# A change to a kernel

A Trainium2 kernel in raw Bass. Each change is traced through the code before it is run; then its result is given, and at the end why.

## The inputs

The reference program's inputs, by name, type and shape:

~~~text
x: float32 [4, 128, 64, 64]
L0_conv_g_w: float32 [64, 128]
L0_conv_g_b: float32 [64]
L0_conv_theta_w: float32 [64, 128]
L0_conv_theta_b: float32 [64]
L0_conv_phi_w: float32 [64, 128]
L0_conv_phi_b: float32 [64]
L0_conv_W_w: float32 [128, 64]
L0_conv_W_b: float32 [128]
L1_conv_Wq: float32 [128, 128]
L1_conv_bq: float32 [128]
L1_conv_Wk: float32 [128, 128]
L1_conv_bk: float32 [128]
L1_conv_Wv: float32 [128, 128]
L1_conv_bv: float32 [128]
~~~

## The kernel

This version passes the check below. Parts that the changes do not touch are left out, as marked.

~~~python
from contextlib import ExitStack
import concourse.bass as bass
from concourse import mybir
ALU = mybir.AluOpType
ACT = mybir.ActivationFunctionType
AX = mybir.AxisListType
F32 = mybir.dt.float32
F32R = mybir.dt.float32r
P = 128
QB = 512
KT = 128
TPG = 2
GC = TPG * QB
SUB = QB // P
P_BUFS = 8
# ... lines 16 to 19 left out
LAG = 3
# ... lines 21 to 39 left out
PHI_AT, G_AT = (11, 9), (13, 12)
OPEN_PHI_AT, OPEN_G_AT = 2, 4
K_AT, V_AT = 11, 11
MOVES_AT = ({6: 0, 8: 1, 10: 2, 12: 3, 14: 4}, {1: 5, 3: 6, 5: 7})
NEXT_Q_AT, NEXT_Q_AT_PAIRS = 14, 15
DIAG_AT = 14
ROW_AT = 15
K_LO_AT = 12
# ... lines 48 to 54 stand in the diff
SENT = tuple(range(4, 16))
ZERO_AT = 14
class Stage:
    def __init__(self, t, layer, b, keys, prev=None, prev_nth=None, prev_b=None, prepares=None, made=None,
                 made_keys=None, prepared_before=None, nxt=None, opening=False, late_values=False):
        self.t, self.layer, self.b, self.keys = t, layer, b, keys
        self.prev, self.prev_nth, self.prev_b = prev, prev_nth, prev_b
        self.prepares, self.made, self.made_keys = prepares, made, made_keys
        self.prepared_before, self.nxt = prepared_before, nxt
        self.opening, self.late_values = opening, late_values
class Step:
    def __init__(self, stage, i, i_known, blocks):
        self.stage, self.layer, self.b, self.i, self.i_known = stage, stage.layer, stage.b, i, i_known
        self.parity = i_known % 2
        self.g = stage.t * blocks + i
        self.nth = self.b * blocks + i
# ... lines 71 to 75 left out
        last = i_known == blocks - 1
# ... lines 77 to 80 left out
        self.ends = self.nxt is None
        self.joins = self.layer == 1 and self.prev == 1 and len(WHOLE[self.b]) == 1
# ... lines 83 to 92 left out
CONST_PARTS = (("wt_theta", P), ("wt_phi", P), ("wt_g", P // 2), ("vec", 8), ("g_bias", 2),
               ("wt_out", P), ("wt_q", P), ("wk", P), ("wt_v", P), ("idt", P))
FIRST_CONSTS = 5
def build(nc, x, consts, out):
    B, C, N = x.shape
    IC = P // 2
    assert C == P and 2 * IC == P and N % (2 * QB) == 0
    BLOCKS = N // QB
    TILES = N // KT
    GROUPS = TILES // TPG
    PIECES = SUB * BLOCKS
    PAIRS = PIECES // 2
    HALF = QB // 2
    assert all(GROUPS == len(a) and sum(a) == PIECES for a in PIECES_AT)
    assert BLOCKS == 8 and LAG == 3 and GROUPS == 2 * P_BUFS
    assert all(sum(len(a) for a in places) == PAIRS for places in (PAIRS_AT, PAIRS_BEHIND_1))
    ADDS = len(ADDED_0)
    assert sorted((SEED_0,) + SENT_0 + ADDED_0) == list(range(GROUPS))
    TPC = QB // KT
    SCALES = (1.0, float(C) ** -0.5)
    X_PARTS = 4
    pieces = [(t, c) for c in range(BLOCKS) for t in range(SUB)]
    pairs = [(t, c) for c in range(BLOCKS // 2) for t in range(SUB)]
    with ExitStack() as ctx:
        def sb(name, shape, dt=F32):
            return ctx.enter_context(nc.sbuf_tensor(name, shape, dt))
        def sem(name):
            return ctx.enter_context(nc.semaphore(name))
        mid = nc.dram_tensor("mid", [B, C, N], F32, kind="Internal").ap()
        scores = ctx.enter_context(nc.psum_tensor("scores", [P, 2, GC], F32))
        rough = ctx.enter_context(nc.psum_tensor("rough", [P, GC], F32))
        acc_out = ctx.enter_context(nc.psum_tensor("acc_out", [P, 2, QB], F32))
        query_max = rough[:, 0:SUB]
# ... lines 126 to 132 left out
        v_vals = sb("v_vals", [P, QB])
        v_hi = sb("v_hi", [P, BLOCKS - 1, QB], F32R)
        v_lo = sb("v_lo", [P, BLOCKS - 1, QB], F32R)
        p_lo = sb("p_lo", [P, len(HI_SLOTS), GC], F32R)
# ... lines 137 to 142 left out
        whole = sb("whole", [P, QB])
        probs_at = nc.sbuf_base
        probs = sb("probs", [P, P_BUFS, GC])
        sb("p_hi_tail", [P, len(HI_SLOTS) - SHARED_BUFS, GC], F32R)
        p_hi = nc.alloc_sbuf_tensor_at("p_hi", [P, len(HI_SLOTS), GC], F32R,
                                       offset=probs_at + (P_BUFS - SHARED_BUFS) * GC * 4)
        diag = sb("diag", [P, 2, QB], F32R)
        piece_max = sb("piece_max", [P, SUB, BLOCKS])
        sums_at = nc.sbuf_base
        sums = sb("sums", [P, GC])
        qry_pad = nc.alloc_sbuf_tensor_at("qry_pad", [P, TPG, QB], F32R, offset=sums_at)
        sent_sums = sb("sent_sums", [P, TPG, GC])
        shift_rows = sb("shift_rows", [P, 2, QB], F32R)
        share = sb("share", [P, KT], F32R)
        total = sb("total", [P, QB])
        o_sb = sb("o_sb", [P, QB])
        rparts = sb("rparts", [P, 2, SUB], F32R)
        rdiag = sb("rdiag", [P, 2, QB], F32R)
        result = sb("result", [P, QB])
        const_sb = sb("const_sb", [P, sum(w for _, w in CONST_PARTS)])
# ... lines 163 to 168 left out
        wt_q, wk, wt_v, idt = part["wt_q"], part["wk"], part["wt_v"], part["idt"]
# ... lines 170 to 174 left out
        def first_image(c):
            return probs[:, 0:4].rearrange("p a (h c) -> p (a h) c", c=QB)[:, c]
# ... lines 177 to 209 left out
        s_whole = sem("s_whole")
        s_plus = sem("s_plus")
        s_copied = sem("s_copied")
        s_sent_0 = sem("s_sent_layer_0")
        s_used = sem("s_used")
        s_y = sem("s_y")
        s_fold = sem("s_fold")
        s_seed = sem("s_seed")
# ... lines 218 to 223 stand in the diff
        s_rdiag = sem("s_rdiag")
        s_rden = sem("s_rden")
        s_wy = sem("s_wy")
        s_norm = sem("s_norm")
        s_done = sem("s_done")
        s_mid = sem("s_mid")
        s_stored = sem("s_stored")
        def cols(t, i, n=QB):
            return t[:, bass.ds(i * n, n)] if not isinstance(i, int) else t[:, i * n:(i + 1) * n]
# ... lines 233 to 236 left out
        def held(c):
            return cols((g_vals, hold)[c // 4], c % 4)
        def rd(ap):
            return ap.bitcast(F32)
# ... lines 241 to 245 left out
        def run_all(eng, block):
# ... lines 247 to 250 left out
            for b in range(B - 2):
# ... lines 252 to 257 left out
            run_stage(eng, Stage(2 * B - 2, 1, B - 2, keys=0, prev=0, prev_nth=(B - 1) * BLOCKS + last, prev_b=B - 1,
                                 prepares="late", made=B - 1, made_keys=1, prepared_before="kv",
                                 nxt=(1, B - 1, 1)), block)
            run_stage(eng, Stage(2 * B - 1, 1, B - 1, keys=1, prev=1, prev_nth=(B - 2) * BLOCKS + last, prev_b=B - 2,
                                 late_values=True), block)
        def slot(st, s):
            return (st.groups_before + s) % SHARP_BUFS if st.layer else SLOTS_0[s % P_BUFS]
        def hi_part(s):
            return p_hi[:, HI_SLOTS[s % len(HI_SLOTS)]]
        def used(g, s):
            return g * GROUPS + s + 1 + P_BUFS
        def added(nth, s):
            return nth * ADDS + max(ADDED_0.index(s), 1) + P_BUFS
        def joined(nth):
            return nth * ADDS + ADDS + P_BUFS
        def sent_0(nth, s):
            return 16 * (nth * len(SENT_0) + SENT_0.index(s) + 1)
# ... lines 275 to 283 left out
        def sent(nth, s):
            return 16 * (nth * len(SENT) // TPG + (s - SENT[0]) // TPG + 1)
        def v_lows(b, c):
            return sum(BLOCKS - split_none(n) for n in range(b)) + c + 1 - (split_none(b) and c > WHOLE_CHUNK)
        def split_none(b):
            return len(WHOLE[b]) == TPG
        def v_parts(b, c):
            if c == WHOLE_CHUNK:
                return v_half[:, 0], v_half[:, 1]
            return v_hi[:, v_chunk(c)], v_lo[:, v_chunk(c)]
        def split_columns(c, src):
            return src[:, 0:HALF] if c == WHOLE_CHUNK else src
        def by_transfer(nth):
            return len(WHOLE[nth // BLOCKS]) == 1 and nth % BLOCKS != BLOCKS - 1
        def joins(nth, kind):
            return sum(by_transfer(n) == kind for n in range(nth + 1))
        def v_chunk(c):
            return c - (c > WHOLE_CHUNK)
        def whole_of(g, s):
            return g * GROUPS + s + 3
        def summed(eng, nth, s):
            if s < 2 * SEEDS:
                eng.wait_ge(s_seed, seeded(nth, s))
            else:
                eng.wait_ge(s_sent[s % TPG], sent(nth, s))
        def probs_free_0(eng, st, s):
# ... lines 310 to 314 left out
                summed_0(eng, st.prev_nth, s + P_BUFS)
            elif st.prev == 1 and s < SHARP_BUFS:
                eng.wait_ge(s_p_lo, halved(st.prev_nth, GROUPS - SHARP_BUFS + s))
                summed(eng, st.prev_nth, GROUPS - SHARP_BUFS + s)
            elif st.prev == 1:
                eng.wait_ge(s_used, used(st.g - 1, s + P_BUFS))
        def probs_free_1(eng, st, s):
            if s >= SHARP_BUFS or st.prev == 1:
# ... lines 323 to 329 stand in the diff
                summed(eng, nth, last)
            else:
                last = P_BUFS + SLOTS_0.index(s)
                eng.wait_ge(s_used, used(st.g - 1, last))
                summed_0(eng, st.prev_nth, last)
        def moved_of(g):
            t, i = divmod(g, BLOCKS)
            if layer_of(t) == 1 or t >= 1 and i == BLOCKS - 1:
                return ()
            return MOVED_FIRST if t >= 2 and i == 0 else MOVED
        def moved_until(g, s):
            return sum(len(moved_of(n)) for n in range(g)) + moved_of(g).index(s) + 1
        def shifted(nth, s):
            return nth * GROUPS + s + 1
        def fold(eng, layer, g, nth):
            if layer == 0:
                eng.wait_ge(s_plus, added(nth, GROUPS - 1))
                eng.wait_ge(s_sent_0, sent_0(nth, SENT_0[-1]))
                eng.tensor_tensor(sums[:], sums[:], sent_sums[:, 0], ALU.add).then_inc(s_plus, 1)
                eng.wait_ge(s_plus, joined(nth))
                halves = sums[:, 0:QB], sums[:, QB:GC]
            else:
                if by_transfer(nth):
                    eng.wait_ge(s_moved_sums, 16 * joins(nth, True))
                else:
                    eng.wait_ge(s_sent[0], sent(nth, GROUPS - 2))
                    eng.wait_ge(s_sent[1], sent(nth, GROUPS - 1))
                    eng.tensor_tensor(sent_sums[:, 0], sent_sums[:, 0], sent_sums[:, 1], ALU.add).then_inc(s_join, 1)
                    eng.wait_ge(s_join, joins(nth, False))
                halves = sent_sums[:, 0, 0:QB], sent_sums[:, 0, QB:GC]
            eng.wait_ge(s_den, g + 1)
            eng.tensor_tensor(total[:], *halves, ALU.add).then_inc(s_fold, 1)
        def add(eng, st, s):
            if s in ADDED_0[1:]:
                eng.wait_ge(s_whole, whole_of(st.g, s))
            if s == ADDED_0[1]:
                if st.prev == 0:
                    eng.wait_ge(s_fold, st.g)
                elif st.prev == 1:
                    eng.wait_ge(s_rough, rough_until(st.g))
                eng.tensor_tensor(sums[:], probs[:, slot(st, ADDED_0[0])], probs[:, slot(st, s)],
                                  ALU.add).then_inc(s_plus, 1)
# ... lines 372 to 380 stand in the diff
            return ((), (), ()) if not st.by_pair else PAIRS_BEHIND_1 if st.prev == 1 else PAIRS_AT
        def pieces_at(st):
            return [0] * GROUPS if not st.by_piece else PIECES_AT[2 if st.padded else st.layer]
        def before(st):
            return st.prev, st.g - 1, st.prev_nth, 1 - st.parity
        def two_banks(m):
            return cols(rough, m % 2)
        rough_pair = rough[:].rearrange("p (h c) -> p h c", c=QB)
        pair_banks = (rough_pair, acc_out[:])
        def half(h):
            return slice(h * IC, (h + 1) * IC)
        def tiles_of_half(src, h):
            return src.rearrange("p (a h k) -> p a h k", h=TPG, k=KT)[:, :, h]
        def layer_of(t):
            return 0 if t < 2 else 1 if t == 2 * B - 1 else 1 - t % 2
        def rough_until(g):
            return sum((PAIRS, PIECES)[layer_of(n // BLOCKS) or padded_queries(n)] for n in range(g + 1))
        def padded_queries(g):
            t, i = divmod(g, BLOCKS)
            return layer_of(t) == 0 and t >= 2 and i == 0
        def pads_until(g):
            return TPG * sum(padded_queries(n) for n in range(g + 1))
        block = ctx.enter_context(nc.Block())
        @block.sync
        def _(sp):
            early = sum(w for _, w in CONST_PARTS[:FIRST_CONSTS])
            sp.dma_start(const_sb[:, 0:early], consts[:, 0:early]).then_inc(s_const, 16)
            for k in range(X_PARTS):
                sp.dma_start(probs[:, k], cols(x[0], k, GC)).then_inc(s_x0[k], 16)
                if k == 1:
                    sp.dma_start(const_sb[:, early:], consts[:, early:]).then_inc(s_late_const, 16)
            def load_q(g, layer, b, i):
# ... lines 413 to 416 left out
                sp.dma_start(x_q[:], cols(image((x, mid)[layer], b), i)).then_inc(s_xq, 16)
            def load_residual(g, layer, b, i):
                sp.wait_ge(s_done, g + 2)
                settle(sp)
                sp.dma_start(x_res[:], cols(image((x, mid)[layer], b), i)).then_inc(s_xres, 16)
            def store_mid(b, i):
                settle(sp)
                sp.dma_start(cols(image(mid, b), i), mid_new[:]).then_inc(s_mid, 16)
            def store_out(b, i):
                settle(sp)
                sp.dma_start(cols(image(out, b), i), result[:]).then_inc(s_stored, 16)
            def load_kv(st, layer, c):
# ... lines 429 to 431 left out
                sp.dma_start(x_kv[:], cols(image((x, mid)[layer], st.stage.made), c)).then_inc(s_xkv, 16)
# ... lines 433 to 457 left out
            def copy_probs(st):
                sp.wait_ge(s_whole, whole_of(st.g, SEED_0))
                if st.prev == 0:
                    sp.wait_ge(s_plus, joined(st.prev_nth))
                elif st.prev == 1:
                    sp.wait_ge(s_fold, st.g)
                settle(sp)
                sp.dma_start(sent_sums[:, 0], probs[:, slot(st, SEED_0)]).then_inc(s_copied, 16)
# ... lines 466 to 483 left out
            sp.wait_ge(s_done, 2 * B * BLOCKS + 2)
            store_out(B - 1, BLOCKS - 1)
            sp.wait_ge(s_stored, 16 * B * BLOCKS + 16)
            sp.wait_ge(s_mid, 16 * B * BLOCKS + 32)
        @block.tensor
        def _(pe):
            mm = nc.tensor.matmul
            def project(place, w, src, done):
                mm(place, w, src, start=True, stop=True).then_inc(done, 1)
            def project_halves(place, src):
                for h in range(TPG):
                    last = mm(place[half(h), 0:HALF].rearrange("p (a k) -> p a k", k=KT), wt_phi[:, half(h)],
                              tiles_of_half(src, h), start=True, stop=True)
                last.then_inc(p_phi, 1)
            def project_keys(place, w, src, done):
                width = w.shape[1]
                for k in range(TPC):
                    last = mm(place[:, k * width:(k + 1) * width], src[:, k * KT:(k + 1) * KT], w,
# ... lines 502 to 506 left out
            def rough_piece(keys, parity, piece, place):
                t, c = piece
                mm(place, qry_a[:, parity, t * P:(t + 1) * P], cols(keys, c), start=True, stop=True).then_inc(s_rough, 1)
            def padded_piece(keys, piece, place):
                t, c = piece
                mm(place, qry_pad[:, c % TPG, t * P:(t + 1) * P], cols(keys, c // TPG), start=True,
                   stop=True).then_inc(s_rough, 1)
            def rough_of_pair(keys, parity, pair, places):
                t, c = pair
                for h in range(TPG):
                    last = mm(places[:, h], qry_a[half(h), parity, t * P:(t + 1) * P], cols(keys, c)[half(h)],
                              start=True, stop=True)
                last.then_inc(s_rough, 1)
            def shift_row(g, parity):
                pe.wait_ge(s_diag, g + 1)
                pe.wait_ge(s_done, g + 1)
                mm(acc_out[:, parity], ones_r[:], diag[:, parity], start=True, stop=True).then_inc(s_row, 1)
            def score_group(st, s, between=None):
                if st.layer == 1 and s >= 2:
                    pe.wait_ge(s_shifted, shifted(st.nth, s - 2))
                elif s < 2 and st.prev == 1:
                    pe.wait_ge(s_shifted, shifted(st.prev_nth, GROUPS + s - 2))
                elif s - 2 in st.moved:
                    pe.wait_ge(s_moved, moved_until(st.g, s - 2))
                elif s < 2 and st.prev == 0 and GROUPS + s - 2 in moved_of(st.g - 1):
                    pe.wait_ge(s_moved, moved_until(st.g - 1, GROUPS + s - 2))
                else:
                    pe.wait_ge(s_whole, whole_of(st.g, s - 2))
# ... lines 535 to 537 left out
                if st.layer == 0:
                    k = slice(s * KT, (s + 1) * KT)
# ... lines 540 to 542 left out
                    for n, (keys, qry) in enumerate(products):
# ... lines 544 to 549 left out
                        for h in range(TPG):
                            last = mm(scores[:, s % 2, h * QB:(h + 1) * QB], keys[half(h)], qry[half(h)],
# ... lines 552 to 556 left out
                for h in range(TPG):
                    k = slice((s * TPG + h) * KT, (s * TPG + h + 1) * KT)
# ... lines 559 to 561 left out
                    mm(place, hi[:, k], qa, start=True, stop=False)
                    mm(place, lo[:, k], qa, start=False, stop=False)
                    if s == 0 and h == 0:
                        pe.wait_ge(l_q, g + 1)
                    last = mm(place, hi[:, k], qb, start=False, stop=True)
                last.then_inc(s_scores, 1)
            def halved_values(b, first_block, g, nth, parity, s):
                if s == 0:
                    pe.wait_ge(s_done, g + 1)
                    pe.wait_ge(s_row_sb, g + 1)
                if first_block:
                    pe.wait_ge(l_v, v_lows(b, s // TPG))
                pe.wait_ge(s_p_lo, halved(nth, s))
                for h in range(TPG):
                    k = slice((s % TPG * TPG + h) * KT, (s % TPG * TPG + h + 1) * KT)
                    hi, lo = (part[:, k] for part in v_parts(b, s // TPG))
                    at = slice(h * QB, (h + 1) * QB)
                    tile = s * TPG + h
                    mm(acc_out[:, parity], hi, hi_part(s)[:, at], start=tile == 0, stop=False)
                    mm(acc_out[:, parity], hi, p_lo[:, s % len(HI_SLOTS), at], start=False, stop=False)
                    last = mm(acc_out[:, parity], lo, hi_part(s)[:, at], start=False, stop=tile == TILES - 1)
                last.then_inc(s_used, 1)
            def value_batch(vals, g, parity, first):
                if first == 0:
                    pe.wait_ge(s_done, g + 1)
                    pe.wait_ge(s_row_sb, g + 1)
                for s in range(first, first + BATCH):
                    pe.wait_ge(s_whole, whole_of(g, s))
                    for h in range(TPG):
                        p = probs[:, SLOTS_0[s % P_BUFS], h * QB:(h + 1) * QB]
                        last = mm(acc_out[h * IC:(h + 1) * IC, parity], cols(vals, s * TPG + h, IC), p,
                                  start=s == 0, stop=s == GROUPS - 1)
# ... lines 594 to 603 stand in the diff
                    halved_values(st.prev_b, False, st.g - 1, st.prev_nth, 1 - st.parity, GROUPS + s - LAG)
# ... lines 605 to 611 stand in the diff
                elif s >= LAG and st.layer == 1:
                    halved_values(st.b, st.opens, st.g, st.nth, st.parity, s - LAG)
                if s > BATCH and s % BATCH == BATCH_AT and st.layer == 0:
                    value_batch(g_first if st.stage.opening else g_vals, st.g, st.parity, s - BATCH - BATCH_AT)
            def denominators(g, parity):
                pe.wait_ge(s_y, g + 1)
                pe.wait_ge(s_fold, g + 1)
                for t in range(SUB):
# ... lines 620 to 628 stand in the diff
                mm(acc_out[:, parity], wt_out, o_sb[:], start=True, stop=True).then_inc(s_wy, 1)
            def small_products():
                pe.wait_ge(s_late_const, 16)
                mm(rough[:, QB:QB + 2], wk, ones[:, 0:2], start=True, stop=True)
                mm(rough[:, QB + 2:QB + 4], wt_out, g_bias, start=True, stop=True).then_inc(s_small, 1)
            def busy(n):
                for _ in range(n):
                    mm(scores[:, 0, 0:QB], ones[:], total[:], start=True, stop=True)
# ... lines 637 to 642 left out
            def first_g(c):
                if c >= 2:
                    pe.wait_ge(h_g, c - 1)
                project_keys(scores[:, c % 2, QB:GC], wt_phi_g, first_image(c), p_g)
# ... lines 647 to 681 left out
            def block_program(st):
                at = pieces_at(st)
                mid, before_values, behind_values = pairs_at(st)
                free_bank = acc_out[:, 1 - st.parity]
                stage = st.stage
                m = 0
                def piece():
# ... lines 689 to 694 left out
                    if m == 0 and st.padded:
                        pe.wait_ge(s_zero, pads_until(st.g + 1) // TPG)
                        pe.wait_ge(h_pad, pads_until(st.g + 1))
                    if t == 0 and st.padded:
                        pe.wait_ge(h_phi, st.nxt_b * BLOCKS + c // TPG * TPG + 2)
# ... lines 700 to 727 left out
                for s in range(GROUPS):
# ... lines 729 to 744 left out
                    def row():
                        if stage.prepares == "kv":
                            pe.wait_ge(h_v, stage.made * BLOCKS + st.i + 1)
                            if st.i != WHOLE_CHUNK or not split_none(stage.made):
# ... lines 749 to 769 left out
                    if s == rden_at(st) and st.prev is not None:
                        reciprocal_rows(st.g - 1, 1 - st.parity)
# ... lines 772 to 784 left out
                    if s == V_AT and stage.prepares in ("kv", "late"):
                        pe.wait_ge(s_xkv, 16 * st.g + 16)
                        pe.wait_ge(s_done, st.g + 2)
                        project_keys(free_bank, wt_v, x_kv[:], p_v)
                    if s in behind_values:
                        pair()
                    if s == NEXT_Q_AT and st.next_q and not st.by_pair:
                        pe.wait_ge(s_reduced, rough_until(st.g + 1) + 1)
# ... lines 793 to 801 stand in the diff
            def copy(dst, src, bias=None, scale=1.0):
                if bias is None:
                    return nc.scalar.activation(dst, src, ACT.Copy)
                return nc.scalar.activation(dst, src, ACT.Identity, bias=bias, scale=scale)
            def scaled(dst, src, scale):
                return nc.scalar.activation(dst, src, ACT.Copy, scale=scale)
            def take_q_hi(g, layer, parity, src):
                act.wait_ge(p_q, g + 1)
                copy(qry_a[:, parity], src, (TH_B, Q_B)[layer]).then_inc(h_q, 1)
            def pad_q(g, parity):
                act.wait_ge(s_zero, pads_until(g) // TPG)
                act.wait_ge(h_q, g + 1)
                for h in range(TPG):
                    copy(qry_pad[half(h), h], rd(qry_a[half(h), parity])).then_inc(h_pad, 1)
            def take_phi(n, keys, c, src, buf):
                act.wait_ge(p_phi, n + 1)
                copy(buf[:, 0:HALF], src[:, 0:HALF], PHI_B)
                copy(cols(keys_a[keys], c, HALF), src[:, 0:HALF], PHI_B).then_inc(h_phi, 1)
            def take_g(n, vals, c, src):
                act.wait_ge(p_g, n + 1)
                copy(cols(vals, c, TPC * IC), src[:, 0:TPC * IC]).then_inc(h_g, 1)
            def make_k(n, keys, c, src):
                act.wait_ge(l_k, n + 1)
                copy(cols(keys_a[keys], c), src, K_B, K_S).then_inc(s_k_hi, 1)
                copy(whole[:], src, K_B, K_S).then_inc(h_k, 1)
            def take_v(n, c, src):
                act.wait_ge(p_v, n + 1)
                if c == WHOLE_CHUNK and not split_none(n // BLOCKS):
                    copy(v_vals[:, HALF:QB], src[:, HALF:QB])
                    copy(v_half[:, 0], src[:, 0:HALF]).then_inc(h_v, 1)
                else:
                    copy(v_vals[:] if c == WHOLE_CHUNK else v_hi[:, v_chunk(c)], src).then_inc(h_v, 1)
            def hold_v(n, c, src):
                act.wait_ge(p_v, n + 1)
                copy(held(c), src).then_inc(h_hold, 1)
            def move_v(g, c):
                act.wait_ge(s_used, used(g, TPG * c + 1))
                act.wait_ge(h_hold, c + 1)
                copy(v_vals[:] if c == WHOLE_CHUNK else v_hi[:, v_chunk(c)], held(c)).then_inc(h_v, 1)
            def shift_to_row(g, parity):
                act.wait_ge(s_row, g + 1)
                copy(shift_rows[:, parity], acc_out[:, parity]).then_inc(s_row_sb, 1)
            def reciprocal_diag(g, part):
                act.wait_ge(s_rparts, 2 * g + part + 1)
                for t in range(SUB):
                    last = scaled(rdiag[:, part, t * P:(t + 1) * P], idt, rd(rparts[:, part, t:t + 1]))
                last.then_inc(s_rdiag, 1)
            def take_output(g, parity):
                act.wait_ge(s_used, (g + 1) * GROUPS + P_BUFS)
                act.wait_ge(s_done, g + 2)
                copy(o_sb[:], acc_out[:, parity]).then_inc(s_y, 1)
# ... lines 853 to 859 stand in the diff
                        act.wait_ge(s_plus, added(st.prev_nth, GROUPS - SHARED_BUFS + HI_SLOTS[s % ahead]))
                    nc.scalar.activation(hi_part(s), place, ACT.Exp, scale=SCALES[1])
                nc.scalar.activation(place, place, ACT.Exp, scale=SCALES[1]).then_inc(s_whole, 1)
            def probs_moved(st, s):
                act.wait_ge(s_moved, moved_until(st.g, s))
                place = probs[:, slot(st, s)]
                nc.scalar.activation(place, place, ACT.Exp, scale=SCALES[0]).then_inc(s_whole, 1)
            def probs_direct(st, s):
                act.wait_ge(s_scores, st.g * GROUPS + s + 1)
                probs_free_0(act, st, s)
                nc.scalar.activation(probs[:, slot(st, s)], scores[:, s % 2], ACT.Exp,
                                     scale=SCALES[0]).then_inc(s_whole, 1)
# ... lines 872 to 875 left out
            for kind, n in (("phi", 0), ("phi", 1)) + BEHIND_FIRST:
                if kind == "phi":
                    if n >= 2:
                        act.wait_ge(l_phi, n)
                    take_phi(n, 0, n, scores[:, n % 2, 0:QB], (whole, x_kv)[n % 2])
                elif kind == "g":
                    act.wait_ge(p_g, n + 1)
                    copy(cols(g_first, n, TPC * IC).rearrange("p (a k) -> p a k", k=IC),
                         scores[:, n % 2, QB:GC].rearrange("p (a k) -> p a k", k=P)[:, :, IC:P]).then_inc(h_g, 1)
# ... lines 885 to 887 left out
            def block_program(st):
                free_bank = acc_out[:, 1 - st.parity]
                stage = st.stage
                def prepare_phi(c, s, phi_at, g_at):
                    n = stage.made * BLOCKS + c
                    if s == phi_at + 1:
# ... lines 894 to 896 left out
                        take_phi(n, stage.made_keys, c, free_bank, whole)
# ... lines 898 to 905 left out
                for s in range(GROUPS):
# ... lines 907 to 911 left out
                    if s in st.moved and (s < GROUPS - 2 or not st.by_pair):
# ... lines 913 to 915 left out
                    if s == GROUPS - 1 and st.next_q:
                        act.wait_ge(s_scores, (st.g + 1) * GROUPS)
# ... lines 918 to 920 left out
                    if st.by_pair and s == GROUPS - 1:
# ... lines 922 to 926 left out
                    if s in (DEN_AT + 1, DEN_AT + 2) and st.prev is not None:
                        reciprocal_diag(st.g - 1, s - DEN_AT - 1)
# ... lines 929 to 934 left out
                    if s == V_AT + 1 and stage.prepares == "kv":
                        take_v(stage.made * BLOCKS + st.i, st.i, free_bank)
                    if s == V_AT + 1 and stage.prepares == "late":
                        hold_v(stage.made * BLOCKS + st.i, st.i, free_bank)
                    if stage.prepares == "late" and st.new_keys and s in MOVES_AT[0]:
                        move_v(st.g, MOVES_AT[0][s])
                    if stage.late_values and st.opens and s in MOVES_AT[1]:
                        move_v(st.g - 1, MOVES_AT[1][s])
# ... lines 943 to 949 stand in the diff
            def reduce_piece(n, piece, src):
                t, c = piece
                dve.wait_ge(s_rough, n + 1)
                nc.vector.reduce_max(piece_max[:, t, c:c + 1], src, AX.X).then_inc(s_reduced, 1)
            def reduce_pair(n, pair, src):
                t, c = pair
                dve.wait_ge(s_rough, n + 1)
                nc.vector.reduce_max(piece_max[:, t, TPG * c:TPG * (c + 1)], src, AX.X).then_inc(s_reduced, 1)
            def split_q(g, layer, parity, src):
                dve.wait_ge(h_q, g + 1)
                nc.vector.scalar_tensor_tensor(out=qry_b[:, parity], in0=src, scalar=(TH_B, Q_B)[layer],
                                               in1=rd(qry_a[:, parity]), op0=ALU.add,
                                               op1=ALU.subtract).then_inc(l_q, 1)
            def shift(g, parity):
# ... lines 964 to 966 left out
                nc.vector.tensor_tensor(
                    diag[:, parity].rearrange("p (t c) -> p t c", c=P),
                    neg_ident[:].unsqueeze(1).to_broadcast([P, SUB, P]),
                    query_max.unsqueeze(2).to_broadcast([P, SUB, P]), ALU.mult).then_inc(s_diag, 1)
            def shift_scores(st, s):
                dve.wait_ge(s_scores, st.g * GROUPS + s + 1)
                probs_free_1(dve, st, s)
                dve.wait_ge(s_row_sb, st.g + 1)
                nc.vector.tensor_tensor(
                    probs[:, slot(st, s)].rearrange("p (h c) -> p h c", c=QB),
                    scores[:, s % 2].rearrange("p (h c) -> p h c", c=QB),
                    rd(shift_rows[:, st.parity]).unsqueeze(1).to_broadcast([P, TPG, QB]), ALU.add).then_inc(s_shifted, 1)
            def move_scores(st, s):
                dve.wait_ge(s_scores, st.g * GROUPS + s + 1)
                probs_free_0(dve, st, s)
                dve.wait_ge(s_row_sb, st.g + 1)
                nc.vector.tensor_tensor(
                    probs[:, slot(st, s)].rearrange("p (h c) -> p h c", c=QB),
                    scores[:, s % 2].rearrange("p (h c) -> p h c", c=QB),
                    rd(shift_rows[:, st.parity]).unsqueeze(1).to_broadcast([P, TPG, QB]), ALU.add).then_inc(s_moved, 1)
            def split_v(n, c, src):
                dve.wait_ge(h_v, n + 1)
                hi, lo = v_parts(n // BLOCKS, c)
                nc.vector.tensor_tensor(lo, split_columns(c, src), rd(hi), ALU.subtract).then_inc(l_v, 1)
            def reciprocals(g, parity):
                dve.wait_ge(s_den, g + 2)
                den = acc_out[:, parity, 0:2 * SUB].rearrange("p (t c) -> p t c", c=2)[:, :, 0:1]
                rcol = acc_out[:, parity, 2 * SUB:3 * SUB]
                nc.vector.reciprocal(rcol.unsqueeze(2), den).then_inc(s_rcol, 1)
                dve.wait_ge(s_rcol, g + 1)
                nc.vector.tensor_copy(rparts[:, 0], rcol).then_inc(s_rparts, 1)
                dve.wait_ge(s_rparts, 2 * g + 1)
                nc.vector.tensor_tensor(rparts[:, 1], rcol, rd(rparts[:, 0]), ALU.subtract).then_inc(s_rparts, 1)
            def normalise(layer, g, nth, parity):
                dve.wait_ge(s_rden, g + 1)
                if layer == 0:
                    nc.vector.tensor_tensor(o_sb[:], o_sb[:], acc_out[:, parity], ALU.mult).then_inc(s_norm, 1)
# ... lines 1004 to 1009 stand in the diff
                    dve.wait_ge(s_wy, nth + 1)
                    dve.wait_ge(s_mid, 16 * nth + 32)
                    src, dst, bias = acc_out[:, parity], mid_new[:], OUT_B
                else:
                    dve.wait_ge(s_norm, g + 1)
                    dve.wait_ge(s_stored, 16 * nth + 16)
                    src, dst, bias = acc_out[:, parity], result[:], V_B
                nc.vector.scalar_tensor_tensor(out=dst, in0=src, scalar=bias, in1=x_res[:],
                                               op0=ALU.add, op1=ALU.add).then_inc(s_done, 1)
            for free, n in ((s_reduced, 1), (s_whole, 2), (s_plus, P_BUFS),
                            (s_den, 1), (s_used, P_BUFS), (s_done, 2), (s_stored, 16),
# ... lines 1021 to 1023 left out
            nc.vector.memset(total[:], 1.0).then_inc(s_fill, 1)
# ... lines 1025 to 1028 left out
            for m, pair in enumerate(pairs):
                reduce_pair(m, pair, pair_banks[m % 2])
                if m == 0:
                    dve.wait_ge(s_late_const, 16)
                    nc.vector.tensor_scalar(neg_ident[:], idt, -1.0, None, ALU.mult).then_inc(s_neg, 1)
# ... lines 1034 to 1037 left out
            nc.vector.tensor_tensor(OUT_B, rough[:, QB + 2:QB + 3], vec[:, 7:8], ALU.add).then_inc(s_vec, 1)
            dve.wait_ge(s_vec, 2)
            split_q(1, 0, 1, rough[:, 0:QB])
            def block_program(st):
# ... lines 1042 to 1049 left out
                for s in range(GROUPS):
# ... lines 1051 to 1058 left out
                        finish(*before(st))
                    if s == DIAG_AT and st.nxt is not None:
                        shift(st.g + 1, 1 - st.parity)
                    if st.layer == 1 and at[s] == 3:
                        reduce_piece(rough_until(st.g) + m, pieces[m], two_banks(m))
                        m += 1
                    behind_pair = s > 0 and s in before_values
                    if s in st.moved and not behind_pair:
# ... lines 1067 to 1072 stand in the diff
                    if st.layer == 0 and at[s] == 3:
                        reduce_piece(rough_until(st.g) + m, pieces[m], two_banks(m))
                        m += 1
                    reduce(before_values, s)
                    if s in st.moved and behind_pair:
                        move_scores(st, s)
                    if s == V_LO_AT and st.stage.prepares == "kv" and (st.i != WHOLE_CHUNK or not split_none(st.stage.made)):
                        split_v(st.stage.made * BLOCKS + st.i, st.i, acc_out[:, 1 - st.parity])
                    reduce(behind_values, s)
# ... lines 1082 to 1089 stand in the diff
        @block.gpsimd
        def _(pool):
            def lo_part(dst, w, hi, done):
                nc.gpsimd.tensor_tensor(dst, w, rd(hi), ALU.subtract).then_inc(done, 1)
            def split_phi(n, keys, c, buf):
                pool.wait_ge(h_phi, n + 1)
                lo_part(cols(keys_b[keys], c, HALF), buf[:, 0:HALF], cols(keys_a[keys], c, HALF), l_phi)
            def split_k(n, keys, c):
                pool.wait_ge(h_k, n + 1)
                lo_part(cols(keys_b[keys], c), whole[:], cols(keys_a[keys], c), l_k)
            def split_held(n, c):
                pool.wait_ge(h_v, n + 1)
                lo_part(v_lo[:, v_chunk(c)], held(c), v_hi[:, v_chunk(c)], l_v)
            def split_probs(st, s):
                pool.wait_ge(s_whole, whole_of(st.g, s))
                lo_part(p_lo[:, s % len(HI_SLOTS)], probs[:, slot(st, s)], hi_part(s), s_p_lo)
            def seed(st, s):
                pool.wait_ge(s_whole, whole_of(st.g, s + 1))
                if st.prev is not None:
                    pool.wait_ge(s_fold, st.g)
                nc.gpsimd.tensor_tensor(sent_sums[:, s // 2], probs[:, slot(st, s)], probs[:, slot(st, s + 1)],
                                        ALU.add).then_inc(s_seed, 1)
            def send_0(st, s):
                pool.wait_ge(s_whole, whole_of(st.g, s))
                if s == SENT_0[0]:
                    pool.wait_ge(s_copied, 16 * st.nth + 16)
                else:
                    pool.wait_ge(s_sent_0, sent_0(st.nth, SENT_0[SENT_0.index(s) - 1]))
                settle(pool)
                nc.gpsimd.dma_start(sent_sums[:, 0], probs[:, slot(st, s)], accum_op=ALU.add).then_inc(s_sent_0, 16)
            def join(nth):
                pool.wait_ge(s_sent[0], sent(nth, GROUPS - 2))
# ... lines 1122 to 1127 stand in the diff
                    pool.wait_ge(s_seed, seeded(st.nth, 2 * (s - SENT[0])))
                else:
                    pool.wait_ge(s_sent[s % TPG], sent(st.nth, s - TPG))
                settle(pool)
                nc.gpsimd.dma_start(sent_sums[:, s % TPG], probs[:, slot(st, s)],
                                    accum_op=ALU.add).then_inc(s_sent[s % TPG], 16)
            nc.gpsimd.memset(share[:].bitcast(F32), 1.0 / IC).then_inc(s_ones, 1)
            for c in range(BLOCKS):
                split_phi(c, 0, c, (whole, x_kv)[c % 2])
            def zero_pads(st):
                pool.wait_ge(s_fold, st.g)
                nc.gpsimd.memset(qry_pad[:].bitcast(F32), 0.0).then_inc(s_zero, 1)
            def block_program(st):
                stage = st.stage
                for s in range(GROUPS):
# ... lines 1143 to 1145 left out
                        c = MOVES_AT[1][s - 1]
                        split_held(st.b * BLOCKS + c, c)
                    if st.joins and s == JOIN_AT:
                        join(st.prev_nth)
                    if s == (FOLD_JOINED_AT if st.joins else FOLD_AT[st.prev][st.layer]):
                        layer, g, nth, _ = before(st)
                        fold(pool, layer, g, nth)
                    if st.layer == 0 and s in SENT_0:
# ... lines 1154 to 1165 stand in the diff
                        c = st.i + 1 if stage.opening else st.i
                        split_phi(stage.made * BLOCKS + c, stage.made_keys, c, whole)
                    if s == K_LO_AT and stage.prepares in ("kv", "late"):
                        split_k(stage.made * BLOCKS + st.i, stage.made_keys, st.i)
                    if stage.prepares == "late" and st.new_keys and s - 1 in MOVES_AT[0]:
                        c = MOVES_AT[0][s - 1]
                        if c != WHOLE_CHUNK:
                            split_held(stage.made * BLOCKS + c, c)
            run_all(pool, block_program)
def kernel(x, L0_conv_g_w, L0_conv_g_b, L0_conv_theta_w, L0_conv_theta_b, L0_conv_phi_w, L0_conv_phi_b,
# ... lines 1176 to 1194 left out
    parts = {
# ... lines 1196 to 1198 left out
        "idt": np.eye(P, dtype=np.float32), "vec": vec, "g_bias": g_bias,
# ... lines 1200 to 1211 left out
~~~

## The check

Each version is built for the chip and then run in the instruction-level simulator with its race detector on. The run must end, and the outputs must be finite and agree with the reference within bounds. A version can fail by a data race, a semaphore race, a deadlock, NaN or inf, wrong values, a read of memory that it has not written, or a refusal by the build. The simulator fills memory that was never written with NaN and refuses most reads of bytes that still belong to an earlier tile. The race detector takes semaphore waits and drains, with what follows from them, as order. Queue order serves between TensorE's matmuls and transposes, except in the row-tile case below; on another engine it does not order a compute instruction's write after an earlier compute instruction's read, whatever the distance. It also counts as data races, when nothing orders them, two engines on one PSUM bank and 32-partition quadrant, reads included; two matmuls from different row tiles of one tiling mode into one bank and quadrant; and two Pool instructions in which different Q7 cores both read or both write the same 16 partitions, the cores being counted from each operand's start partition. A wait on an engine's compute instruction covers its earlier compute instructions. Most reads of SBUF or PSUM bytes last written under another tensor's name are refused, padding included.

## Change 1, to the kernel above

~~~diff
--- before.py
+++ after.py
@@ -48,7 +48,8 @@
 V_LO_AT = 13
 WHOLE_CHUNK = 1
 WHOLE = ((3,), (3,), (2, 3), (2, 3))
-HALVED = tuple(tuple(s for s in range(16) if s not in whole) for whole in WHOLE)
+WHOLE_END = (2, 3, 8, 13, 14, 15)
+ADDED_END = (12, 13, 14, 15)
 SEEDS = 2
 SEED_AT = ({2: 0, 3: 2}, {3: 0, 4: 2})
 JOIN_AT, FOLD_JOINED_AT = 2, 3
@@ -218,6 +219,9 @@
         s_sent = [sem(f"s_sent_{n}") for n in range(TPG)]
         s_join = sem("s_join")
         s_moved_sums = sem("s_moved_sums")
+        s_end_join = sem("s_end_join")
+        s_end_sum = sem("s_end_sum")
+        s_end_diag = sem("s_end_diag")
         s_den = sem("s_den")
         s_rcol = sem("s_rcol")
         s_rparts = sem("s_rparts")
@@ -323,7 +327,7 @@
                 nth, g, last = st.nth, st.g, s - SHARP_BUFS
                 if last < 0:
                     nth, g, last = st.prev_nth, st.g - 1, last + GROUPS
-                if last in WHOLE[nth // BLOCKS]:
+                if last in wholes(nth):
                     eng.wait_ge(s_used, used(g, last))
                 else:
                     eng.wait_ge(s_p_lo, halved(nth, last))
@@ -372,9 +376,12 @@
             elif s in ADDED_0[2:]:
                 eng.wait_ge(s_plus, added(st.nth, ADDED_0[ADDED_0.index(s) - 1]))
                 eng.tensor_tensor(sums[:], sums[:], probs[:, slot(st, s)], ALU.add).then_inc(s_plus, 1)
+        def wholes(nth):
+            return WHOLE_END if nth == B * BLOCKS - 1 else WHOLE[nth // BLOCKS]
+        def halves(nth):
+            return tuple(s for s in range(GROUPS) if s not in wholes(nth))
         def halved(nth, s):
-            b, i = divmod(nth, BLOCKS)
-            return BLOCKS * sum(len(a) for a in HALVED[:b]) + i * len(HALVED[b]) + HALVED[b].index(s) + 1
+            return sum(len(halves(n)) for n in range(nth)) + halves(nth).index(s) + 1
         def rden_at(st):
             return RDEN_AT_PAIRS if st.by_pair and st.prev == 0 else RDEN_AT
         def pairs_at(st):
@@ -594,10 +601,11 @@
                     last.then_inc(s_used, 1)
             def value_group(st, s):
                 pe.wait_ge(s_whole, whole_of(st.g, s))
+                vals = v_vals if s // TPG == WHOLE_CHUNK else held(s // TPG)
                 for h in range(TPG):
                     p = probs[:, slot(st, s), h * QB:(h + 1) * QB]
-                    last = mm(acc_out[:, st.parity], cols(v_vals, s % TPG * TPG + h, KT), p,
-                              start=False, stop=False)
+                    last = mm(acc_out[:, st.parity], cols(vals, s % TPG * TPG + h, KT), p,
+                              start=False, stop=s * TPG + h == TILES - 1)
                 last.then_inc(s_used, 1)
             def values(st, s):
                 if s < LAG and st.prev == 1:
@@ -605,7 +613,7 @@
                 if s == BATCH_AT and st.prev == 0:
                     first = st.stage.opening or (st.opens and st.layer == 0)
                     value_batch(g_first if first else g_vals, st.g - 1, 1 - st.parity, GROUPS - BATCH)
-                if s >= LAG and st.layer == 1 and s - LAG in WHOLE[st.b]:
+                if s >= LAG and st.layer == 1 and s - LAG in wholes(st.nth):
                     if st.opens:
                         pe.wait_ge(h_v, st.b * BLOCKS + WHOLE_CHUNK + 1)
                     value_group(st, s - LAG)
@@ -620,9 +628,11 @@
                     last = mm(acc_out[:, parity, 2 * t:2 * t + 2], total[:, t * P:(t + 1) * P], ones[:, 0:2],
                               start=True, stop=True)
                 last.then_inc(s_den, 1)
-            def reciprocal_rows(g, parity):
-                pe.wait_ge(s_rdiag, 2 * g + 2)
+            def reciprocal_rows(g, parity, ends=False):
+                pe.wait_ge(s_rdiag, 2 * g + (1 if ends else 2))
                 mm(acc_out[:, parity], ones_r[:], rdiag[:, 0], start=True, stop=False)
+                if ends:
+                    pe.wait_ge(s_end_diag, 1)
                 mm(acc_out[:, parity], ones_r[:], rdiag[:, 1], start=False, stop=True).then_inc(s_rden, 1)
             def out_projection(g, parity):
                 pe.wait_ge(s_norm, g + 1)
@@ -793,9 +803,12 @@
                         next_queries(st.g + 2, st.next_q[0], two_banks(1))
                 if st.ends:
                     for s in range(GROUPS - LAG, GROUPS):
-                        halved_values(st.b, False, st.g, st.nth, st.parity, s)
+                        if s in wholes(st.nth):
+                            value_group(st, s)
+                        else:
+                            halved_values(st.b, False, st.g, st.nth, st.parity, s)
                     denominators(st.g, st.parity)
-                    reciprocal_rows(st.g, st.parity)
+                    reciprocal_rows(st.g, st.parity, ends=True)
             run_all(pe, block_program)
         @block.scalar
         def _(act):
@@ -853,7 +866,7 @@
             def probs_shifted(st, s):
                 act.wait_ge(s_shifted, shifted(st.nth, s))
                 place = probs[:, slot(st, s)]
-                if s in HALVED[st.b]:
+                if s in halves(st.nth):
                     ahead = len(HI_SLOTS)
                     act.wait_ge(s_used, used(st.g, s - ahead) if s >= ahead else used(st.g - 1, s + GROUPS - ahead))
                     if st.prev == 0 and HI_SLOTS[s % ahead] < SHARED_BUFS and s < P_BUFS:
@@ -943,7 +956,6 @@
                 if st.ends:
                     take_output(st.g, st.parity)
                     reciprocal_diag(st.g, 0)
-                    reciprocal_diag(st.g, 1)
             run_all(act, block_program)
         @block.vector
         def _(dve):
@@ -1004,6 +1016,26 @@
                 else:
                     nc.vector.tensor_tensor(acc_out[:, parity], o_sb[:], acc_out[:, parity],
                                             ALU.mult).then_inc(s_norm, 1)
+            def add_end(st, n, onto, s):
+                dve.wait_ge(s_whole, whole_of(st.g, s))
+                if n:
+                    dve.wait_ge(s_end_sum, n)
+                nc.vector.tensor_tensor(sums[:], onto, probs[:, slot(st, s)], ALU.add).then_inc(s_end_sum, 1)
+            def fold_end(st):
+                add_end(st, 1, sums[:], ADDED_END[2])
+                dve.wait_ge(s_end_join, 1)
+                dve.wait_ge(s_end_sum, 2)
+                nc.vector.tensor_tensor(sums[:], sums[:], sent_sums[:, 0], ALU.add).then_inc(s_end_sum, 1)
+                add_end(st, 3, sums[:], ADDED_END[3])
+                dve.wait_ge(s_end_sum, 4)
+                dve.wait_ge(s_den, st.g + 1)
+                nc.vector.tensor_tensor(total[:], sums[:, 0:QB], sums[:, QB:GC], ALU.add).then_inc(s_fold, 1)
+            def diag_end(g):
+                dve.wait_ge(s_rparts, 2 * g + 2)
+                for t in range(SUB):
+                    last = nc.vector.tensor_scalar(rdiag[:, 1, t * P:(t + 1) * P], idt, rd(rparts[:, 1, t:t + 1]), None,
+                                                   ALU.mult)
+                last.then_inc(s_end_diag, 1)
             def finish(layer, g, nth, parity):
                 dve.wait_ge(s_xres, 16 * g + 16)
                 if layer == 0:
@@ -1067,6 +1099,8 @@
                         move_scores(st, s)
                     if st.layer == 1:
                         shift_scores(st, s)
+                    if st.ends and s == GROUPS - 2:
+                        add_end(st, 0, probs[:, slot(st, ADDED_END[0])], ADDED_END[1])
                     for _ in range(min(at[s], 2)):
                         reduce_piece(rough_until(st.g) + m, pieces[m], two_banks(m))
                         m += 1
@@ -1082,8 +1116,9 @@
                 if st.next_q:
                     split_q(st.g + 2, st.next_q[0], st.parity, two_banks(1))
                 if st.ends:
-                    fold(dve, st.layer, st.g, st.nth)
+                    fold_end(st)
                     reciprocals(st.g, st.parity)
+                    diag_end(st.g)
                     normalise(st.layer, st.g, st.nth, st.parity)
                     finish(st.layer, st.g, st.nth, st.parity)
             run_all(dve, block_program)
@@ -1122,6 +1157,11 @@
                 pool.wait_ge(s_sent[1], sent(nth, GROUPS - 1))
                 settle(pool)
                 nc.gpsimd.dma_start(sent_sums[:, 0], sent_sums[:, 1], accum_op=ALU.add).then_inc(s_moved_sums, 16)
+            def join_end(st):
+                last = SENT[-1] - len(ADDED_END)
+                pool.wait_ge(s_sent[0], sent(st.nth, last - 1))
+                pool.wait_ge(s_sent[1], sent(st.nth, last))
+                nc.gpsimd.tensor_tensor(sent_sums[:, 0], sent_sums[:, 0], sent_sums[:, 1], ALU.add).then_inc(s_end_join, 1)
             def send(st, s):
                 pool.wait_ge(s_whole, whole_of(st.g, s))
                 if s - TPG not in SENT:
@@ -1154,12 +1194,14 @@
                         send_0(st, s)
                     elif st.layer == 0:
                         add(pool, st, s)
-                    if st.layer == 1 and s in HALVED[st.b]:
+                    if st.layer == 1 and s in halves(st.nth):
                         split_probs(st, s)
-                    if st.layer == 1 and s in SENT:
+                    if st.layer == 1 and s in SENT and not (st.ends and s in ADDED_END):
                         send(st, s)
                     if st.layer == 1 and s in SEED_AT[st.joins]:
                         seed(st, SEED_AT[st.joins][s])
+                    if st.ends and s == GROUPS - 1:
+                        join_end(st)
                     if stage.opening and st.opens and s == OPEN_PHI_AT + 1:
                         split_phi(BLOCKS, stage.made_keys, 0, whole)
                     if s == PHI_AT[st.prev or 0] + 1 and stage.prepares == "phi" and not (stage.opening and st.new_keys):
~~~

### Trace

1. The hunks, in order.
 - Constants: `HALVED` goes; `WHOLE_END = (2, 3, 8, 13, 14, 15)` and `ADDED_END = (12, 13, 14, 15)` come in.
 - Semaphores: `s_end_join`, `s_end_sum` and `s_end_diag` are added.
 - `probs_free_1`: the choice of wait goes by `wholes(nth)`.
 - `wholes`, `halves`, `halved`: counts of `s_p_lo` per block.
 - `value_group`: weights from `held(s // TPG)` outside chunk 1; the stop flag at tile 31.
 - `values`: the test goes by `wholes(st.nth)`.
 - `reciprocal_rows`: with `ends`, the first matmul waits `s_rdiag` 2g+1 and the second waits `s_end_diag`.
 - The PE tail: groups 13 to 15 go by kind, and `ends=True` is passed.
 - ScalarE: `halves` in `probs_shifted`; `reciprocal_diag(st.g, 1)` removed.
 - VectorE: `add_end`, `fold_end`, `diag_end`; buffers `sums`, `total`, `rdiag[:, 1]`.
 - Pool: `join_end` on `sent_sums`; no send of groups 12 to 15 in the end block.

2. Counts of `s_p_lo`. `halved` sums `len(halves(n))` over earlier blocks, then adds the position in `halves(nth)`. Only nth = B*BLOCKS-1 differs: halves are 0, 1, 4, 5, 6, 7, 9, 10, 11, 12. Pool runs `split_probs` for exactly `s in halves(st.nth)`, so group 0 gives base+1, group 9 gives base+7 and group 12 gives base+10. PE waits `halved(nth, s)` only for those groups. The local `halves` inside `fold` shadows the function, but `fold` never calls it. The counts agree.

3. Accumulation in the end block. Group 0 is halved and has `start=tile == 0`. Groups 2, 3 and 8 go through `value_group` in the loop at s = 5, 6 and 11; 13, 14 and 15 go in the tail. For group 15 and h = 1, `s * TPG + h` is 31 = TILES-1, so the stop is there. Each of 16 groups increments `s_used` once, which meets `take_output`'s `(g + 1) * GROUPS + P_BUFS`.

4. Do the new reads of `held` find values? Groups 8, 13, 14 and 15 have chunks 4, 6, 7 and 7, all in `hold`, columns `(s % 2 * 2 + h) * 128`, the same as the index into `v_hi`. `hold_v` wrote those chunks in the late stage. ScalarE has since incremented `s_whole` for the group, and a wait on it covers earlier ScalarE writes. The declaration of `hold` is left out, so a later alias cannot be read here; no printed line of the last stage writes it.

5. Does `probs_free_1` ask for a send that no longer happens? For end-block s up to 15 it asks for `s - SHARP_BUFS`. With at least four buffers the highest is group 11, which is still sent. The value of `SHARP_BUFS` is left out, so nothing is claimed from it.

6. The sums. Seeds put 0+1 and 2+3 into the two halves of `sent_sums`; sends add 4 to 11. In `join_end`, `last` is 15-4 = 11, so the waits are for groups 10 and 11, the last sends of each half. VectorE then forms 12+13 (`s_end_sum` 1), +14 (2), + `sent_sums[:, 0]` after `s_end_join` (3), +15 (4), and `total` after waiting 4. All 16 groups are in once. The first `add_end` sits at s = 14 and needs `whole_of(g, 13)`; `shift_scores` for 13 was issued earlier on VectorE, so that dependency points backward. `sums` and its alias `qry_pad` were last used for layer 0, stages before; the chain fold, `s_den` and VectorE's wait in `reciprocals` orders that. `total` keeps the `s_den` wait at g+1.

7. New `rdiag[:, 1]` writer. `diag_end` waits `s_rparts` 2g+2. PE's read for block g-1 precedes its denominators of g, and VectorE has passed `s_den` g+2, so the overwrite is ordered. PE reads it after `s_end_diag` 1, incremented by the last of four tensor_scalars. Operands are SBUF with a `[P, 1]` scalar, which is legal.

8. The removed `reciprocal_diag(st.g, 1)` takes a wait along: ScalarE's wait for `s_rparts` 2g+2, and PE's wait for `s_rdiag` 2g+2 behind it. What did those protect besides `rdiag[:, 1]`? In `reciprocals`, `rcol = acc_out[:, parity, 2 * SUB:3 * SUB]`, columns 8 to 11 of PSUM bank `acc_out[:, parity]`. VectorE's order for block g:
 - `reciprocal` writes `rcol`;
 - `tensor_copy(rparts[:, 0], rcol)` raises `s_rparts` to 2g+1;
 - after waiting 2g+1, `tensor_tensor(rparts[:, 1], rcol, rd(rparts[:, 0]), ALU.subtract)` reads `rcol` again and raises it to 2g+2.

9. PE's chain now. `reciprocal_diag(g, 0)` waits `s_rparts` 2 * g + 0 + 1 = 2g+1 and raises `s_rdiag` to 2g+1. PE waits `s_rdiag` 2g+1 and issues `mm(acc_out[:, parity], ones_r[:], rdiag[:, 0], start=True, stop=False)`. That writes all 512 columns of the bank, columns 8 to 11 included, on all 128 partitions. Both calls pass `st.parity`, so the bank is the same.

10. Is there any other order between that matmul and the subtraction's PSUM read? The matmul's ancestors on VectorE end at the copy, value 2g+1. The subtraction is after the copy and signals only 2g+2. `s_end_diag` is waited on between the two matmuls, after the first has been issued. `s_den` and `s_fold` lie before `reciprocals`. VectorE waits on nothing from this matmul before the subtraction. So nothing orders the pair. ScalarE's four small activations lie in between in time, yet time is not order for a detector that counts waits.

11. The Trainium skill's page "PSUM — Partial Sum Buffer" states that a TensorE write and a VectorE read on the same bank and quadrant at once raise `PSUM_COLLISION`, and it advises guarding by bank and quadrant. Here the bytes also coincide: a start matmul overwrites the reciprocals that `rparts[:, 1]` is computed from. The second matmul is safe, since `s_end_diag` follows 2g+2.

12. Weighing. The value groups, counts, sums and join close on the printed lines; `hold` and `SHARP_BUFS` stay partly unseen. One fault is present on every schedule: PE's first reciprocal matmul of the end block against VectorE's second read of `rcol` in `acc_out[:, parity]`, left unordered when the `s_rdiag` wait dropped from 2g+2 to 2g+1. The forecast is that the race detector reports a data race there, near the end of the run.

Verdict before the run: it fails with a data race (chance of passing: 4 in 100).

### Result

The version failed with a data race.

~~~text
PsumBankConflict: PSUM bank conflict (core 0): PE WRITE(acc_out) and the earlier DVE READ(acc_out) both use PSUM bank 7, partitions 0-31, and nothing orders them: the earlier instruction is DVE instruction #2850 and engine PE is only synchronized with DVE instructions through #2849.
Prior Instruction I-32509 : DVE TensorTensor wait:S[s_rparts]>=127 out=[dt.float32r@rparts_set+4:[[8, 128], [1, 4]]] in=[dt.float32@acc_out_set+520:[[1024, 128], [1, 4]], dt.float32@rparts_set:[[8, 128], [1, 4]]] op=AluOpType.subtract  update:S[s_rparts]++1
Current Instruction I-19351 :  PE Matmult wait:S[s_rdiag]>=127 out=[dt.float32@acc_out_set+512:[[1024, 128], [1, 512]]] in=[dt.float32r@rdiag_set:[[1024, 128], [1, 512]], dt.float32r@ones_r_set:[[128, 128], [1, 128]]] start_tensor_calc=True stop_tensor_calc=False tile_size=(128, 128) tile_position=(0, 0) 
~~~

## Trying a fix

Step 10 found it. With g = 63, DVE #2850 is the subtraction reading `rcol` (acc_out+520) after `s_rparts` 127; PE's matmul on `s_rdiag` 127 overwrites bank 7, synchronized only through #2849, the copy. PE must wait `s_rparts` 128 first; `rdiag[:, 1]` can stay on VectorE.

~~~diff
--- before.py
+++ after.py
@@ -631,4 +631,6 @@
             def reciprocal_rows(g, parity, ends=False):
                 pe.wait_ge(s_rdiag, 2 * g + (1 if ends else 2))
+                if ends:
+                    pe.wait_ge(s_rparts, 2 * g + 2)
                 mm(acc_out[:, parity], ones_r[:], rdiag[:, 0], start=True, stop=False)
                 if ends:
~~~

The subtraction itself raises `s_rparts` to 2g+2, so the wait orders its PSUM read before the first matmul. VectorE needs nothing from PE before that increment, so no cycle forms, and no later increment can race with the wait. What follows is only `diag_end`, the second matmul, `normalise` and `finish`, ordered by `s_end_diag`, `s_rden` and `s_norm`. The remaining risk is a fault hidden in that short tail or in the values. Chance of passing: 93 in 100.

The patched version passed the check.

The patch cures the fault on the check's terms, though it was not run on a chip. It gives up only the unsafe overlap with the subtraction; the first matmul still need not wait for `diag_end`. The forecast's "needs nothing from PE" is false: `reciprocals` has `dve.wait_ge(s_den, g + 2)`, raised earlier, so no cycle. Nor is its "only" tail complete: `store_out(B - 1, BLOCKS - 1)` follows. "PE must wait `s_rparts`" is too narrow: a later VectorE increment also serves.

## Why change 1 failed

The deciding rule is that a PE write and a VectorE read of one PSUM bank and quadrant need an order. The Trainium skill's PSUM page makes such an overlap a chip error. Before the change, `reciprocal_diag(st.g, 1)` waited for the subtraction and PE waited for that call. Four ScalarE activations precede the matmul and the subtraction is tiny, so an actual overlap is unlikely; not run on a chip.

The trace in hindsight. The forecast before the change's run was right. Steps 8 to 10 decided it and hold: the dropped wait had also covered the second read of `rcol`. The patched version's pass settles, for the simulator, the doubts of steps 4 and 5, which rested on the left-out declaration of `hold` and the unprinted value of `SHARP_BUFS`, since those lines are the same there. It also agrees with the counts in steps 2, 3 and 6. The trace named no second fault, and none showed.

To carry over. When a change relaxes or moves a semaphore wait before a PSUM access, list every access by another engine to that bank and quadrant that the old wait covered, including a second read of the same values, and not only the operand whose producer moved. Check that some other order still covers each.
